# A change to a kernel

A Trainium2 kernel in raw Bass. Each change is traced through the code before it is run; then its result is given, and at the end why.

## The inputs

From the reference program:

~~~python
kernel_name = 'mk_adaln_attn_ffn_d1_seqx_r8_4a5e8a'
~~~

The reference program's inputs, by name, type and shape:

~~~text
x: float32 [32, 32, 256]
cond_2048: float32 [32, 256]
L0_cond_W_ih: float32 [256, 768]
L0_cond_W_hh: float32 [256, 768]
L0_cond_b_ih: float32 [768]
L0_cond_b_hh: float32 [768]
L0_attn_W_delta: float32 [256, 128]
L0_attn_W_dt: float32 [128, 256]
L0_attn_b_dt: float32 [256]
L0_attn_W_B: float32 [256, 16]
L0_attn_W_C: float32 [256, 16]
L0_attn_A_log: float32 [256, 16]
L0_attn_D: float32 [256]
L0_cond2_W_emb: float32 [256, 512]
L0_cond2_b_emb: float32 [512]
L0_cond2_g_norm: float32 [256]
L0_cond2_W_qkv: float32 [256, 768]
L0_cond2_g_q: float32 [16]
L0_cond2_g_k: float32 [16]
L0_cond2_W_out: float32 [256, 256]
L0_ffn_w1: float32 [1024, 256]
L0_ffn_b1: float32 [1024]
L0_ffn_ln_g: float32 [1024]
L0_ffn_ln_b: float32 [1024]
L0_ffn_w2: float32 [256, 1024]
L0_ffn_b2: float32 [256]
~~~

## The kernel

This version passes the check below. Parts that the changes do not touch are left out, as marked.

~~~python
from contextlib import ExitStack
import concourse.bass as bass
from concourse import mybir
F32 = mybir.dt.float32
BF16 = mybir.dt.bfloat16
ALU = mybir.AluOpType
ACT = mybir.ActivationFunctionType
AX = mybir.AxisListType
P = 128
B = 32
T = 32
D = 256
Q = D // P
N = 16
R = 128
TC = 4
NBLK = T // TC
STEP = Q * B
BLK = TC * STEP
W = STEP * N
PAD = TC
HEADS = 16
DH = D // HEADS
F = 1024
FK = F // P
TILES = B * T // P
MAGIC = 1.5 * 2.0 ** 23
EPS_Q, EPS_F = 1e-6, 1e-5
LEAST = 1e-5
def count(i, per, more):
    return i * per + more
def build(nc, t_in, out):
    with ExitStack() as ctx:
        def sb(name, shape, dt=F32):
            return ctx.enter_context(nc.sbuf_tensor(name, shape, dt))
        def pb(name, shape, dt=F32):
            return ctx.enter_context(nc.psum_tensor(name, shape, dt))
        def sem(name):
            return ctx.enter_context(nc.semaphore(name))
# ... lines 40 to 76 left out
        hg = sb("hg", [P, 2, TC, STEP])
# ... lines 78 to 89 left out
        delta_g = sb("delta_g", [P, 2, TC, STEP])
        u_g = sb("u_g", [P, 2, TC, STEP])
        decay = sb("decay", [P, 2, Q, N, 32])
        fed = sb("fed", [P, TC, Q, N, 32])
        kept = sb("kept", [P, Q, N, 32])
        state = sb("state", [P, 2, Q, N, 32])
        read = sb("read", [P, 2, TC, Q, N, 32])
        yT = sb("yT", [P, TC, Q, B])
        x2T = sb("x2T", [P, Q, B, PAD + T])
        banks = pb("banks", [P, 8, 512])
        gates = [banks[:, 0], banks[:, 1]]
# ... lines 101 to 104 left out
        unused_abs = kept[:].rearrange("p q n c -> p (q n c)")
        x2 = decay[:].rearrange("p k q n c -> p (k q n c)").rearrange("p (q c) -> p q c", q=Q)
        r1 = gi[:].rearrange("p t c -> p (t c)")
        sq = r1[:, 0:2048].rearrange("p (q c) -> p q c", q=Q)
# ... lines 109 to 126 left out
        xiT = w_hh[:].rearrange("p q j c -> p (q j c)")[:, 0:T * B].bitcast(BF16).rearrange("p (q c) -> p q c", q=Q)
        r4 = state[:].rearrange("p k q n c -> p (k q n c)")
        x_rnd = r4.rearrange("p (i c) -> p i c", i=TILES)
        x_int = w_ih[:].rearrange("p q c -> p (q c)")[:, 0:T * B].bitcast(BF16).rearrange("p (i c) -> p i c", i=TILES)
# ... lines 131 to 166 left out
        hg_ready = sem("hg_ready")
        dg_ready = sem("dg_ready")
        ug_ready = sem("ug_ready")
        dh_ready = sem("dh_ready")
        da_ready = sem("da_ready")
        decay_ready = sem("decay_ready")
        fed_ready = sem("fed_ready")
        kept_ready = sem("kept_ready")
        state_ready = sem("state_ready")
        read_ready = sem("read_ready")
        y_done = sem("y_done")
        yT_ready = sem("yT_ready")
        x2_ready = sem("x2_ready")
        stored = sem("stored")
        pad_ready = sem("pad_ready")
# ... lines 182 to 249 left out
        yt_psum = sem("yt_psum")
        yt_ready = sem("yt_ready")
        rt_psum = sem("rt_psum")
        res_ready = sem("res_ready")
        o_psum = sem("o_psum")
        out_ready = sem("out_ready")
        block = ctx.enter_context(nc.Block())
        LOADS_X = [(w_ih, "w_ih"), (cols, "cols")]
        LOADS = [(h_init, "h_init"), (ident, "ident"), (b_hn, "b_hn"), (w_hh, "w_hh"),
                 (w_delta, "w_delta"), (w_bc, "w_bc"), (w_dt, "w_dt"), (a_log, "a_log"), (eye, "eye")]
        LOADS_B = [(w_emb, "w_emb"), (mean_ones, "mean_ones"), (w_out, "w_out"),
                   (w_qkv, "w_qkv"), (head_ones, "head_ones")]
        PROJ = [(g, c0, cn) for c0, cn in ((0, 2 * TC * B), (256, 384), (640, 384)) for g in range(6)]
        AHEAD = 6
        PROJ_BANKS = ys + spare
        def projections(i, s):
            return range(AHEAD + 2 * s, AHEAD + 2 * s + 2) if i == 0 else range(AHEAD + 8 + s, AHEAD + 9 + s)
        DVE_TILES = ((0, 1), (4, 5))
        POOL_TILES = ((2, 3), (6, 7))
        def wait_normed(engine, i):
            half, n = i // 4, i % 2
            engine.wait_ge(yd_ready if i in DVE_TILES[half] else yp_ready, 2 * half + n + 1)
        @block.sync
        def _(sp):
            sp.dma_start(xT[:, :, 0:256], t_in["xT"][:, :, 0:256]).then_inc(loaded_x, 16)
            for tile, name in LOADS_X:
                sp.dma_start(tile[:], t_in[name]).then_inc(loaded_x, 16)
            for tile, name in LOADS:
                sp.dma_start(tile[:], t_in[name]).then_inc(loaded, 16)
            sp.dma_start(xT[:, :, 256:], t_in["xT"][:, :, 256:]).then_inc(loaded_xr, 16)
            sp.dma_start(w_raw, t_in["w12"]).then_inc(loaded_w, 16)
            for tile, name in LOADS_B:
                sp.dma_start(tile[:], t_in[name]).then_inc(loaded_b, 16)
            for tile, name in ((b1_all, "b1"), (ln_g_all, "ln_g"), (ln_b_all, "ln_b"), (b2_all, "b2")):
                sp.dma_start(tile[:], t_in[name].broadcast_to(list(tile.shape))).then_inc(loaded_b, 16)
            for i in range(TILES):
                sp.wait_ge(out_ready, i + 1)
                sp.dma_start(out[i * P:(i + 1) * P, :], outs[:, i, :]).then_inc(stored, 16)
            sp.wait_ge(stored, 16 * TILES)
        B_IH, B_HH, B_DT, D_SKIP, B_EMB, G_NORM, G_Q, G_K, EVEN = 0, 6, 12, 14, 16, 20, 22, 23, 24
        ALL_B = 16 * (len(LOADS_B) + 4)
        @block.tensor
        def _(pe):
            def project(k):
                g, c0, cn = PROJ[k]
                bank = PROJ_BANKS[k % 4]
                if k == AHEAD:
                    pe.wait_ge(loaded_xr, 16)
                if k >= 4:
                    pe.wait_ge(gi_sb, k - 3)
                for q in range(Q):
                    mm = pe.matmul(bank[:, 0:cn], w_ih[:, q, g * P:(g + 1) * P], xT[:, q, c0:c0 + cn],
                                   start=(q == 0), stop=(q == Q - 1))
                mm.then_inc(gi_psum, 1)
# ... lines 304 to 308 left out
            def gru(i, par, s):
                bank = gates[s % 2]
                if isinstance(i, int) and i == 0 and s == 0:
                    pe.wait_ge(gi_g, AHEAD)
                pe.matmul(bank[:, 0:3 * STEP], ident[:],
                          gi[:, bass.ds(i * TC + s, 1), 0:3 * STEP].rearrange("p o c -> p (o c)"),
                          start=True, stop=False)
                pe.wait_ge(h_ready, count(i, TC, s + 1))
                prev = hs[:, 1 - par, TC - 1] if s == 0 else hs[:, par, s - 1]
                for q in range(Q):
                    for j in range(4):
                        mm = pe.matmul(bank[32 * j:32 * j + 32, 0:3 * STEP], prev[:, q, :], w_hh[:, q, j, :],
                                       start=False, stop=(q == Q - 1))
                mm.then_inc(gates_ready, 1)
            def low_rank(i, par):
                bank = prep[1 - par]
                for q in range(Q):
                    pe.matmul(bank[:, 0:TC * 2 * N], w_bc[:, q, :], hs[:, 1 - par, :, q, :],
                              start=(q == 0), stop=(q == Q - 1))
                for q in range(Q):
                    mm = pe.matmul(bank[:, 384:512], w_delta[:, q, :], hs[:, 1 - par, :, q, :],
                                   start=(q == 0), stop=(q == Q - 1))
                mm.then_inc(low_psum, 1)
            def step_size(i, par):
                bank = prep[1 - par]
                pe.wait_ge(low_ready, count(i, 1, 0))
                pe.wait_ge(bc_ready, count(i, 1, 0))
                for q in range(Q):
                    mm = pe.matmul(bank[:, 128:384].rearrange("p (t q b) -> p t q b", t=TC, q=Q)[:, :, q, :],
                                   w_dt[:, q * P:(q + 1) * P], low[:], start=True, stop=True)
                mm.then_inc(v_psum, 1)
            def sum_states(i, par, s):
                bank = ys[1 - par]
                if s == 0:
                    pe.wait_ge(read_ready, count(i, 1, -1))
                    pe.wait_ge(read_pool, count(i, 3, -3))
                for n in range(s * N // TC, (s + 1) * N // TC):
                    mm = pe.matmul(bank[:, 0:BLK], ident[:],
                                   read[:, 1 - par, :, :, n, :].rearrange("p t q c -> p (t q) c"),
                                   start=(n == 0), stop=(n == N - 1))
                if s == TC - 1:
                    mm.then_inc(y_done, 1)
            def decay_rates(i, par, s):
                if s == 0:
                    pe.wait_ge(steps_ready, count(i, 4, -4))
                for q in range(Q):
                    pe.wait_ge(decay_ready, count(i, Q * TC, Q * s + q + 1 - 2 * Q * TC))
                    pe.matmul(spare[q][:], steps[:, par, s, q, :], rates[:, q].rearrange("p n c -> p (n c)"),
                              start=True, stop=True).then_inc(da_ready, 1)
            def modulation():
                pe.wait_ge(loaded_b, ALL_B)
                for c in range(2 * Q):
                    for q in range(Q):
                        pe.matmul(prep[1][:, c * B:(c + 1) * B], w_emb[:, q, c * P:(c + 1) * P], h_init[:, q, :],
                                  start=(q == 0), stop=(q == Q - 1))
                pe.wait_ge(wsum_ready, 4)
                for half in range(2):
                    mm = pe.matmul(prep[1][:, 4 * B:4 * B + 2], mean_ones[:], w_sum[:, half], start=(half == 0),
                                   stop=(half == 1))
                mm.then_inc(emb_psum, 1)
            def body(i, par, do_gru, do_prep, do_big, do_y):
                for s in range(TC):
                    if do_gru:
                        gru(i, par, s)
                    if isinstance(i, int) and i < 2:
                        for k in projections(i, s):
                            project(k)
                        if i == 1 and s == 0:
                            modulation()
                    if do_big and s == 0:
                        decay_rates(i, par, 0)
                    if do_y and s == 0:
                        sum_states(i, par, 0)
                    if s == 0 and do_prep:
                        if not do_gru:
                            pe.wait_ge(h_ready, T + 1)
                        low_rank(i, par)
                    if do_big and s + 1 < TC:
                        decay_rates(i, par, s + 1)
                    if s == 1 and do_prep:
                        step_size(i, par)
                    if do_y and s > 0:
                        sum_states(i, par, s)
            body(0, 0, True, False, False, False)
            body(1, 1, True, True, False, False)
            pe.wait_ge(gi_g, len(PROJ))
            pe.wait_ge(rates_ready, Q)
            with pe.Fori(1, NBLK // 2) as m:
                for par in range(2):
                    body(m * 2 + par, par, True, True, True, True)
            body(NBLK, 0, False, True, True, True)
            body(NBLK + 1, 1, False, False, True, True)
            body(NBLK + 2, 0, False, False, False, True)
            for n in range(2):
                for q in range(Q):
# ... lines 404 to 413 left out
            for c in range(2):
# ... lines 415 to 424 left out
                for half in range(Q):
                    pe.wait_ge(qksq_ready, 2 * c + half + 1)
                    for n in range(2):
                        mm = pe.matmul(banks[:, 4 + 2 * half + n], head_ones[:], sq[:, half, n * 512:(n + 1) * 512],
                                       start=True, stop=True)
                    mm.then_inc(qkss_psum, 1)
            pe.wait_ge(qkln_ready, 4)
# ... lines 432 to 438 left out
            def logits(i):
# ... lines 440 to 445 left out
                for half in range(Q):
                    for g in range(4):
                        for r in range(4):
                            c = i * P + 32 * r
                            mm = pe.matmul(banks[32 * r:32 * r + 32, 4 * (i % 2) + g, 64 * half:64 * half + 64],
                                           qT[32 * g:32 * g + 32, half, c:c + 32],
                                           k_split[32 * g:32 * g + 32, half, :, c:c + 32], start=True, stop=True)
                mm.then_inc(s_psum, 1)
            def values(i):
# ... lines 455 to 460 left out
                for half in range(Q):
                    for r in range(4):
                        for g in range(4):
                            f = half * P + 32 * g
                            mm = pe.matmul(banks[32 * g:32 * g + 32, 4 * (i % 2) + r, 64 * half:64 * half + 64],
                                           v_tok[32 * r:32 * r + 32, i, f:f + 32],
                                           p_of[32 * r:32 * r + 32, g, half, :], start=True, stop=True)
                mm.then_inc(pv_psum, 1)
            def project_out(i):
                pe.wait_ge(oT_ready, i + 1)
                for q in range(Q):
                    mm = pe.matmul(banks[:, 4 * (i % 2), 256:512], oT[:, i % 2, q, :], w_out[:, q, :],
                                   start=(q == 0), stop=(q == Q - 1))
                mm.then_inc(z_psum, 1)
# ... lines 475 to 481 left out
            def turn_x(i):
                if i % 4 == 0:
                    pe.wait_ge(xr2, i // 4 + 1)
                if i >= 2:
                    pe.wait_ge(xt_ready, i - 1)
                at = banks[:, 2 + i % 2, 0:P].bitcast(BF16)
                for q in range(Q):
                    mm = pe.transpose(at[:, q * P:(q + 1) * P], x_int[:, i, q * P:(q + 1) * P], ident_b[:])
                mm.then_inc(xt_psum, 1)
# ... lines 491 to 502 left out
            def turn_h(i):
                pe.wait_ge(yq2, i + 1)
                if i >= 2:
                    pe.wait_ge(yt_ready, i - 1)
                at = banks[:, i % 2].bitcast(BF16)
                for j in range(FK):
                    mm = pe.transpose(at[:, j * P:(j + 1) * P], y_int[:, i % 4, j * P:(j + 1) * P], ident_b[:])
                mm.then_inc(yt_psum, 1)
            def second_layer(i):
                pe.wait_ge(yt_ready, i + 1)
                if i >= 2:
                    pe.wait_ge(out_ready, i - 1)
                for j in range(FK):
                    mm = pe.matmul(banks[:, 2 + i % 2, 0:D], yiT[:, i % 4, j, :], w2i[:, j, :],
                                   start=(j == 0), stop=(j == FK - 1))
                mm.then_inc(o_psum, 1)
# ... lines 519 to 524 left out
        def _(act):
            def project(k):
                g, c0, cn = PROJ[k]
                act.wait_ge(gi_psum, k + 1)
                if k >= 4:
                    act.wait_ge(gi_g, k - 3)
                act.activation(giT[:, k % 4, 0:cn], PROJ_BANKS[k % 4][:, 0:cn], ACT.Identity,
                               bias=b_rzn[:, g:g + 1]).then_inc(gi_sb, 1)
# ... lines 533 to 538 left out
            def weight_sum(k):
                w, half = k // 2, k % 2
                if k == 0:
                    act.wait_ge(loaded_w, 16)
                else:
                    act.wait_ge(wsum_ready, k)
                act.activation(unused_abs, w_raw[:, w, half * 1024:(half + 1) * 1024], ACT.Abs,
                               accum_out=w_sum[:, half, w:w + 1]).then_inc(wsum_ready, 1)
            def gru_rz(i, s):
                act.wait_ge(gates_ready, count(i, TC, s + 1))
                act.activation(rz[:], gates[s % 2][:, 0:4 * B], ACT.Tanh, scale=0.5).then_inc(rz_ready, 1)
            def gru_n(i, s):
                act.wait_ge(npre_ready, count(i, TC, s + 1))
                act.activation(n_gate[:], n_pre[:], ACT.Tanh).then_inc(n_ready, 1)
            def exp_decay(i, s):
                for q in range(Q):
                    act.wait_ge(da_ready, count(i, Q * TC, Q * s + q + 1 - 2 * Q * TC))
                    if q == 0:
                        act.wait_ge(kept_ready, count(i, TC, s + 1 - 2 * TC))
                    act.activation(decay[:, s % 2, q].rearrange("p n c -> p (n c)"), spare[q][:], ACT.Exp,
                                   scale=-1.0).then_inc(decay_ready, 1)
            def copy_low(i, par):
                act.wait_ge(low_psum, count(i, 1, 0))
                act.activation(low[:], prep[1 - par][:, 384:512], ACT.Copy).then_inc(low_ready, 1)
                for q in range(Q):
                    to = x2T[:, q, :, bass.ds(i * TC + (PAD - TC), TC)].rearrange("p b t -> p t b")
                    act.activation(to, hs[:, 1 - par, :, q, :], ACT.Copy,
                                   scale=cols[:, D_SKIP + q:D_SKIP + q + 1]).then_inc(dh_ready, 1)
            def soft_exp(i, par):
                act.wait_ge(v_psum, count(i, 1, 0))
                for q in range(Q):
                    act.activation(sp_e[:, :, q, :],
                                   prep[1 - par][:, 128:384].rearrange("p (t q b) -> p t q b", t=TC, q=Q)[:, :, q, :],
                                   ACT.Exp, bias=cols[:, B_DT + q:B_DT + q + 1]).then_inc(spe_ready, 1)
            def soft_log(i, par):
                act.wait_ge(spm_ready, count(i, 1, 0))
                act.activation(sp_l[:], sp_e[:], ACT.Ln, bias=1.0).then_inc(spl_ready, 1)
            def spread_steps(i, par):
                act.wait_ge(delta_ready, count(i, 2, 0))
                if isinstance(i, int) and i == 1:
                    act.wait_ge(zeroed, 2)
                for j in range(4):
                    act.activation(steps[32 * j:32 * j + 32, 1 - par, :, :, 32 * j:32 * j + 32].rearrange("p t q b -> p (t q) b"),
                                   deltaT[32 * j:32 * j + 32].rearrange("p t q b -> p (t q) b"), ACT.Copy).then_inc(steps_ready, 1)
            def body(i, par, do_gru, do_prep, do_big):
                for s in range(TC):
                    if do_gru:
                        gru_rz(i, s)
                        gru_n(i, s)
                    if isinstance(i, int) and i < 2:
                        for k in projections(i, s):
                            project(k)
                    if isinstance(i, int) and i == 0 and s >= 2:
                        weight_sum(2 * s - 4)
                        weight_sum(2 * s - 3)
                    if do_big and s == 0:
                        exp_decay(i, 0)
                    if do_prep and s == 0:
                        copy_low(i, par)
                    if do_big and s + 1 < TC:
                        exp_decay(i, s + 1)
                    if do_prep and s == 1:
                        soft_exp(i, par)
                    if do_prep and s == 2:
                        soft_log(i, par)
                    if do_prep and s == 3:
                        spread_steps(i, par)
            body(0, 0, True, False, False)
            body(1, 1, True, True, False)
            with act.Fori(1, NBLK // 2) as m:
                for par in range(2):
                    body(m * 2 + par, par, True, True, True)
            body(NBLK, 0, False, True, True)
            body(NBLK + 1, 1, False, False, True)
            for q in range(Q):
                act.wait_ge(x2c_ready, q + 1)
# ... lines 615 to 639 left out
            def even_heads(i):
                act.wait_ge(pv_psum, i + 1)
                o_of = banks[:, 4 * (i % 2):4 * (i % 2) + 4, 0:128].rearrange("p r (h e c) -> p h e r c", h=Q, e=2)
                if i >= 2:
                    act.wait_ge(z_psum, i - 1)
                for half in range(Q):
                    act.activation(oT[:, i % 2, half].rearrange("p (r c) -> p r c", r=4), o_of[:, half, 0], ACT.Copy,
                                   scale=cols[:, EVEN:EVEN + 1]).then_inc(oe_ready, 1)
            def take_z(i):
                act.wait_ge(z_psum, i + 1)
                act.activation(z_tok[:, i], banks[:, 4 * (i % 2), 256:512], ACT.Copy).then_inc(zc_ready, 1)
                act.wait_ge(zc_ready, i + 1)
                if i >= 1:
                    act.wait_ge(zsq_ready, i)
                act.activation(x_rnd[:, 0], z_tok[:, i], ACT.Square, accum_out=st[:, 0, i:i + 1]).then_inc(zsq_ready, 1)
# ... lines 655 to 663 left out
            HALF = TILES // 2
# ... lines 665 to 671 left out
            def square(pair):
                for i in (2 * pair, 2 * pair + 1):
                    wait_normed(act, i)
                    if i >= 1:
                        act.wait_ge(ysq_ready, i)
                    act.activation(unused, h_act[:, i], ACT.Square, accum_out=st2[:, 3, i:i + 1]).then_inc(ysq_ready, 1)
            def scale_round(pair):
                act.wait_ge(ysc_ready, pair + 1)
                act.wait_ge(ymx_ready, 2 * pair + 2)
                for i in (2 * pair, 2 * pair + 1):
                    act.activation(h_act[:, i], h_act[:, i], ACT.Identity, scale=st2[:, 7, i:i + 1],
                                   bias=MAGIC).then_inc(yr_ready, 1)
            def copy_turned(pair):
                for i in (2 * pair, 2 * pair + 1):
                    act.wait_ge(yt_psum, i + 1)
                    act.activation(yiT[:, i % 4].rearrange("p j c -> p (j c)"), banks[:, i % 2].bitcast(BF16), ACT.Copy).then_inc(yt_ready, 1)
# ... lines 688 to 692 left out
        def _(dve):
            dve.wait_ge(loaded_x, 48)
            dve.tensor_tensor(b_rzn[:, 0:4], cols[:, B_IH:B_IH + 4], cols[:, B_HH:B_HH + 4], ALU.add).then_inc(bias_ready, 1)
            dve.tensor_copy(b_rzn[:, 4:6], cols[:, B_IH + 4:B_IH + 6]).then_inc(bias_ready, 1)
            def project(k):
                g, c0, cn = PROJ[k]
                dve.wait_ge(gi_sb, k + 1)
                at = (g if g < 4 else g + 2) * B
                dve.transpose(gi[:, c0 // B:(c0 + cn) // B, at:at + B],
                              giT[:, k % 4, 0:cn].rearrange("p (t b) -> p t b", b=B)).then_inc(gi_g, 1)
            dve.wait_ge(loaded, 16 * len(LOADS))
            dve.tensor_copy(hs[:, 1, TC - 1], h_init[:]).then_inc(h_ready, 1)
            dve.transpose(hg[:, 1, TC - 1, :], h_init[:].rearrange("p q b -> p (q b)")).then_inc(hg_ready, 1)
            dve.tensor_copy(gi[:, :, 2 * STEP:3 * STEP], b_hn[:].unsqueeze(1).broadcast_to([P, T, STEP])).then_inc(const_ready, 1)
            for k in range(AHEAD):
                project(k)
            def gru_mid(i, par, s):
                prev = hg[:, 1 - par, TC - 1] if s == 0 else hg[:, par, s - 1]
                dve.wait_ge(rz_ready, count(i, TC, s + 1))
                dve.scalar_tensor_tensor(r_hn[:], rz[:, 0:STEP], 1.0, gates[s % 2][:, 2 * STEP:3 * STEP], ALU.add,
                                         ALU.mult).then_inc(rhn_ready, 1)
                dve.tensor_scalar(z_rest[:], rz[:, STEP:2 * STEP], -0.5, 0.5, ALU.mult, ALU.add).then_inc(z_ready, 1)
                dve.wait_ge(hg_ready, count(i, TC, s + 1))
                dve.scalar_tensor_tensor(z_h2[:], rz[:, STEP:2 * STEP], 1.0, prev, ALU.add, ALU.mult).then_inc(z_ready, 1)
                dve.wait_ge(rhn_ready, count(i, TC, s + 1))
                dve.scalar_tensor_tensor(n_pre[:], r_hn[:], 0.5,
                                         gi[:, bass.ds(i * TC + s, 1), 3 * STEP:].rearrange("p o c -> p (o c)"),
                                         ALU.mult, ALU.add).then_inc(npre_ready, 1)
            def gru_end(i, par, s):
                dve.wait_ge(n_ready, count(i, TC, s + 1))
                dve.wait_ge(z_ready, count(i, 2 * TC, 2 * s + 2))
                dve.tensor_tensor(z_n[:], z_rest[:], n_gate[:], ALU.mult).then_inc(zn_ready, 1)
                if s == 0 and not (isinstance(i, int) and i < 2):
                    dve.wait_ge(v_psum, count(i, 1, -1))
                    dve.wait_ge(ug_ready, count(i, 1, -1))
                    dve.wait_ge(dh_ready, count(i, 2, -2))
                dve.wait_ge(zn_ready, count(i, TC, s + 1))
                dve.scalar_tensor_tensor(hg[:, par, s], z_h2[:], 0.5, z_n[:],
                                         ALU.mult, ALU.add).then_inc(hg_ready, 1)
                dve.wait_ge(hg_ready, count(i, TC, s + 2))
                dve.transpose(hs[:, par, s].rearrange("p q b -> p (q b)"), hg[:, par, s]).then_inc(h_ready, 1)
            def over_n(tile, s):
                return tile[:, s, :].rearrange("p (q c) -> p q c", q=Q).unsqueeze(2).broadcast_to([P, Q, N, 32])
            def states_of(par, s, which):
                at = 2 * N * s + N * which
                return bc[:, par, at:at + N].unsqueeze(1).broadcast_to([P, Q, N]).unsqueeze(3).broadcast_to([P, Q, N, 32])
            def feed(i, par, s):
                if s == 0:
                    dve.wait_ge(ug_ready, count(i, 1, -1))
                    dve.wait_ge(bc_ready, count(i, 1, -1))
                dve.wait_ge(state_ready, count(i, TC, s + 1 - 2 * TC))
                dve.tensor_tensor(fed[:, s], over_n(u_g[:, par], s), states_of(par, s, 0), ALU.mult).then_inc(fed_ready, 1)
            def keep(i, par, s):
                dve.wait_ge(decay_ready, count(i, Q * TC, Q * s + 2 * Q - 2 * Q * TC))
                dve.wait_ge(state_ready, count(i, TC, s - TC))
                dve.tensor_tensor(kept[:], decay[:, s % 2], state[:, (s + 1) % 2], ALU.mult).then_inc(kept_ready, 1)
            def read_out(i, par, s):
                dve.wait_ge(state_ready, count(i, TC, s + 1 - TC))
                dve.tensor_tensor(read[:, par, s], state[:, s % 2], states_of(par, s, 1), ALU.mult).then_inc(read_ready, 1)
            def turn_y(i, par):
                dve.wait_ge(y_done, count(i, 1, -1))
                if isinstance(i, int):
                    dve.wait_ge(x2_ready, i - 2)
                dve.transpose(yT[:].rearrange("p t q b -> p (t q b)"), ys[1 - par][:, 0:BLK]).then_inc(yT_ready, 1)
            def make_rates():
                dve.wait_ge(a_ready_s, 1)
                for q in range(Q):
                    dve.tensor_tensor(rates[:, q], a_pos[:, q].unsqueeze(2).broadcast_to([P, N, 32]),
                                      eye[:].unsqueeze(1).broadcast_to([P, N, 32]), ALU.mult).then_inc(rates_ready, 1)
            def set_up():
                dve.wait_ge(emb_psum, 1)
                for c in range(2 * Q):
                    dve.tensor_scalar(mod[:, c], prep[1][:, c * B:(c + 1) * B], cols[:, B_EMB + c:B_EMB + c + 1], None,
                                      ALU.add).then_inc(emb_taken, 1)
                dve.tensor_scalar(w_scale[:], prep[1][:, 4 * B:4 * B + 2], 1.0 / F, LEAST, ALU.mult, ALU.max).then_inc(emb_taken, 1)
                dve.wait_ge(emb_taken, 5)
                for q in range(Q):
                    dve.tensor_scalar(mod[:, q], mod[:, q], 1.0, cols[:, G_NORM + q:G_NORM + q + 1], ALU.add,
                                      ALU.mult).then_inc(mod_ready, 1)
                dve.reciprocal(w_inv[:], w_scale[:]).then_inc(winv_ready, 1)
# ... lines 773 to 776 left out
                for q in range(Q):
                    dve.tensor_tensor(w_out[:, q, q * P:(q + 1) * P], w_out[:, q, q * P:(q + 1) * P], ident[:], ALU.add).then_inc(small_ready, 1)
            def quantise_weight(step):
                for w, to in enumerate((w1i[:].rearrange("p q c -> p (q c)"), w2i[:].rearrange("p q c -> p (q c)"))):
                    if step == 0:
                        dve.wait_ge(winv_ready, 1)
                        op = dve.tensor_scalar(w_raw[:, w], w_raw[:, w], w_inv[:, w:w + 1], MAGIC, ALU.mult, ALU.add)
                    elif step == 1:
                        dve.wait_ge(wq_done, w + 1)
                        op = dve.tensor_scalar(w_raw[:, w], w_raw[:, w], -MAGIC, -1.0, ALU.add, ALU.max)
                    else:
                        dve.wait_ge(wq_done, w + 3)
                        op = dve.tensor_scalar(to, w_raw[:, w], 1.0, None, ALU.min)
                    op.then_inc(wq_done, 1)
            def body(i, par, do_gru, do_prep, do_big, do_y):
                if do_big:
                    feed(i, par, 0)
                for s in range(TC):
                    if do_gru:
                        gru_mid(i, par, s)
                    if do_prep and s == 2:
                        dve.wait_ge(spe_ready, count(i, 2, 0))
                        dve.tensor_scalar(sp_e[:], sp_e[:], 1e18, None, ALU.min).then_inc(spm_ready, 1)
                    if do_big and s + 1 < TC:
                        feed(i, par, s + 1)
                    if do_prep and s == 3:
                        dve.wait_ge(spl_ready, count(i, 1, 0))
                        for q in range(Q):
                            dve.scalar_tensor_tensor(
                                deltaT[:, :, q, :],
                                prep[1 - par][:, 128:384].rearrange("p (t q b) -> p t q b", t=TC, q=Q)[:, :, q, :],
                                cols[:, B_DT + q:B_DT + q + 1], sp_l[:, :, q, :], ALU.add, ALU.max).then_inc(delta_ready, 1)
                    if do_gru:
                        gru_end(i, par, s)
                    if do_prep and s == 3:
                        dve.wait_ge(delta_ready, count(i, 2, 0))
                        dve.transpose(delta_g[:, 1 - par].rearrange("p t c -> p (t c)"),
                                      deltaT[:].rearrange("p t q b -> p (t q b)")).then_inc(dg_ready, 1)
                    if isinstance(i, int) and i < 2:
                        for k in projections(i, s):
                            project(k)
                    if isinstance(i, int) and i == 0 and s == 3:
                        make_rates()
                    if isinstance(i, int) and i == 1:
                        if s == 0:
                            set_up()
                        else:
                            quantise_weight(s - 1)
                    if do_big:
                        keep(i, par, s)
                    if do_prep and s == 0:
                        dve.wait_ge(low_ready, count(i, 1, 0))
                        if not (isinstance(i, int) and i < 2):
                            dve.wait_ge(read_pool, count(i, 3, -3))
                        dve.transpose(bc[:, 1 - par], prep[1 - par][:, 0:TC * 2 * N]).then_inc(bc_ready, 1)
                    if do_big and s == 1:
                        read_out(i, par, 0)
                if do_y:
                    turn_y(i, par)
            body(0, 0, True, False, False, False)
            body(1, 1, True, True, False, False)
            dve.wait_ge(wq_done, 6)
            with dve.Fori(1, NBLK // 2) as m:
                for par in range(2):
                    body(m * 2 + par, par, True, True, True, True)
            body(NBLK, 0, False, True, True, True)
            body(NBLK + 1, 1, False, False, True, True)
            body(NBLK + 2, 0, False, False, False, True)
            dve.wait_ge(x2_ready, NBLK + 1)
            for q in range(Q):
                dve.tensor_tensor(x2[:, q].rearrange("p (b t) -> p b t", b=B), x2T[:, q, :, PAD:],
                                  xT[:, q].rearrange("p (t b) -> p b t", b=B), ALU.add).then_inc(x2c_ready, 1)
            dve.wait_ge(rt_psum, TILES)
            for h in range(2):
                dve.tensor_tensor(res[:, 4 * h:4 * h + 4], banks[:, 4 + 2 * h:6 + 2 * h].rearrange("p k (i c) -> p (k i) c", c=D),
                                  b2_all[:].unsqueeze(1).broadcast_to([P, 4, D]), ALU.add).then_inc(res_ready, 1)
            for q in range(Q):
                dve.wait_ge(xm_ready, q + 1)
                dve.wait_ge(rstd_ready, 1)
                dve.tensor_tensor(xn[:, q], xn[:, q], rstd, ALU.mult).then_inc(xr_ready, 1)
            for q in range(Q):
                dve.wait_ge(xr_ready, q + 1)
                shift = mod[:, Q + q].unsqueeze(2).broadcast_to([P, B, T])
                dve.tensor_tensor(xn[:, q].rearrange("p (b t) -> p b t", b=B), xn[:, q].rearrange("p (b t) -> p b t", b=B),
                                  shift, ALU.add).then_inc(xn_ready, 1)
            dve.wait_ge(small_ready, 6)
            for c in range(2):
# ... lines 864 to 873 left out
            def less_max(i):
                s_of = banks[:, 4 * (i % 2):4 * (i % 2) + 4, 0:128].rearrange("p g (h c) -> p g h c", c=32)
                dve.wait_ge(s_psum, i + 1)
                dve.tensor_reduce(mx[:, i].rearrange("p (g h) -> p g h", g=4), s_of, AX.X, ALU.max).then_inc(mx_ready, 1)
                dve.wait_ge(mx_ready, i + 1)
                dve.tensor_tensor(e_all[:, i].rearrange("p (g h c) -> p g h c", g=4, c=32), s_of,
                                  mx[:, i].rearrange("p (g h) -> p g h", g=4).unsqueeze(3).broadcast_to([P, 4, 4, 32]),
                                  ALU.subtract).then_inc(sub_ready, 1)
            def invert_sums(i):
                dve.wait_ge(exp_ready, i + 1)
                dve.tensor_reduce(den[:, i], e_all[:, i].rearrange("p (h c) -> p h c", c=32), AX.X, ALU.add).then_inc(den_ready, 1)
                dve.wait_ge(den_ready, i + 1)
                dve.reciprocal(den[:, i], den[:, i]).then_inc(inv_ready, 1)
            def turn_probs(i):
                dve.wait_ge(p_ready, i + 1)
                if i >= 4:
                    dve.wait_ge(pv_psum, i - 3)
                dve.transpose(pT[:, i % 4], e_all[:, i]).then_inc(pT_ready, 1)
            def odd_heads(i):
                dve.wait_ge(oe_ready, 2 * i + 2)
                o_of = banks[:, 4 * (i % 2):4 * (i % 2) + 4, 0:128].rearrange("p r (h e c) -> p h e r c", h=Q, e=2)
                for half in range(Q):
                    to = oT[:, i % 2, half].rearrange("p (r c) -> p r c", r=4)
                    last = dve.scalar_tensor_tensor(to, o_of[:, half, 1], cols[:, EVEN + 1:EVEN + 2], to, ALU.mult, ALU.add)
                last.then_inc(oT_ready, 1)
            def largest_z(i):
                dve.wait_ge(zc_ready, i + 1)
                dve.tensor_reduce(st[:, 1, i:i + 1], z_tok[:, i], AX.X, ALU.max, apply_absolute_value=True).then_inc(zmx_ready, 1)
            AFTER = 2
            for i in range(TILES):
# ... lines 904 to 918 left out
            dve.wait_ge(zmx_ready, TILES)
            dve.tensor_scalar(st[:, 2], st[:, 0], 1.0 / D, EPS_F, ALU.mult, ALU.add).then_inc(c0, 1)
            dve.wait_ge(c0p, 1)
            dve.tensor_tensor(st[:, 4], st[:, 1], st[:, 3], ALU.mult).then_inc(c0, 1)
# ... lines 923 to 930 left out
            for i in range(TILES):
                dve.tensor_scalar(x_rnd[:, i], z_tok[:, i], st[:, 7, i:i + 1], MAGIC, ALU.mult, ALU.add).then_inc(xr1, 1)
                if i % 4 == 3:
                    dve.wait_ge(xr1, i + 1)
                    dve.tensor_scalar(x_int[:, i - 3:i + 1], x_rnd[:, i - 3:i + 1], -MAGIC, None, ALU.add).then_inc(xr2, 1)
            for i in range(TILES):
                dve.wait_ge(h_psum, i + 1)
                k = 4 + 2 * (i % 2)
                dve.scalar_tensor_tensor(h_act[:, i], banks[:, k:k + 2].rearrange("p k c -> p (k c)"), st[:, 6, i:i + 1],
                                         b1_all[:], ALU.mult, ALU.add).then_inc(hb_ready, 1)
            def two(k, pair):
                return st2[:, k, 2 * pair:2 * pair + 2]
            def moments(half):
# ... lines 944 to 952 left out
                dve.tensor_scalar(st2[:, 0, tiles[0]:tiles[-1] + 1], mv[:, tiles[0]:tiles[-1] + 1, 1], EPS_F, None,
                                  ALU.add).then_inc(var_ready, 1)
            def normalise_for_pool(half):
                dve.wait_ge(rv_ready, half + 1)
                for i in POOL_TILES[half]:
                    dve.tensor_scalar(h_act[:, i], h_act[:, i], mv[:, i, 0:1], st2[:, 1, i:i + 1], ALU.subtract,
                                      ALU.mult).then_inc(xh_ready, 1)
            def normalise(half):
                for k, i in enumerate(DVE_TILES[half]):
                    dve.scalar_tensor_tensor(h_act[:, i], h_act[:, i], mv[:, i, 0:1], ln_g_all[:], ALU.subtract,
                                             ALU.mult).then_inc(yg_ready, 1)
                for k, i in enumerate(DVE_TILES[half]):
                    dve.wait_ge(yg_ready, 2 * half + k + 1)
                    dve.scalar_tensor_tensor(h_act[:, i], h_act[:, i], st2[:, 1, i:i + 1], ln_b_all[:], ALU.mult,
                                             ALU.add).then_inc(yd_ready, 1)
            def largest(pair):
                for i in (2 * pair, 2 * pair + 1):
                    wait_normed(dve, i)
                    dve.tensor_reduce(st2[:, 4, i:i + 1], h_act[:, i], AX.X, ALU.max, apply_absolute_value=True).then_inc(ymx_ready, 1)
            def mean_square(pair):
                dve.wait_ge(ysq_ready, 2 * pair + 2)
                dve.tensor_scalar(two(3, pair), two(3, pair), 1.0 / F, EPS_F, ALU.mult, ALU.add).then_inc(ms_ready, 1)
            def token_scales(pair):
                dve.wait_ge(rm_ready, pair + 1)
                dve.wait_ge(ymx_ready, 2 * pair + 2)
                dve.tensor_tensor(two(4, pair), two(4, pair), two(5, pair), ALU.mult).then_inc(yq1, 1)
                dve.wait_ge(yq1, 4 * pair + 1)
                dve.tensor_scalar(two(4, pair), two(4, pair), LEAST, None, ALU.max).then_inc(yq1, 1)
                dve.wait_ge(yq1, 4 * pair + 2)
                dve.reciprocal(two(7, pair), two(4, pair)).then_inc(yq1, 1)
                dve.tensor_scalar(two(6, pair), two(4, pair), 1.0 / 127.0, w_scale[:, 1:2], ALU.mult, ALU.mult).then_inc(yq1, 1)
                dve.wait_ge(yq1, 4 * pair + 4)
                dve.scalar_tensor_tensor(two(7, pair), two(7, pair), 127.0, two(5, pair), ALU.mult, ALU.mult).then_inc(ysc_ready, 1)
            def to_integers(pair):
                for i in (2 * pair, 2 * pair + 1):
                    dve.wait_ge(yr_ready, i + 1)
                    if i >= 4:
                        dve.wait_ge(yt_psum, i - 3)
                    dve.tensor_scalar(y_int[:, i % 4], h_act[:, i], -MAGIC, None, ALU.add).then_inc(yq2, 1)
            def finish(pair):
                for i in (2 * pair, 2 * pair + 1):
                    dve.wait_ge(o_psum, i + 1)
                    dve.scalar_tensor_tensor(outs[:, i], banks[:, 2 + i % 2, 0:D], st2[:, 6, i:i + 1], res[:, i], ALU.mult,
                                             ALU.add).then_inc(out_ready, 1)
            for step, which in ((moments, 0), (normalise_for_pool, 0), (normalise, 0), (largest, 0),
                                (moments, 1), (mean_square, 0), (normalise_for_pool, 1), (largest, 1), (token_scales, 0),
                                (mean_square, 1), (normalise, 1), (token_scales, 1), (to_integers, 0), (largest, 2),
                                (mean_square, 2), (to_integers, 1), (finish, 0), (token_scales, 2), (largest, 3),
                                (finish, 1), (mean_square, 3), (to_integers, 2), (token_scales, 3), (finish, 2),
                                (to_integers, 3), (finish, 3)):
                step(which)
        @block.gpsimd
        def _(pool):
            for s in range(TC):
                pool.memset(state[:, 1, :, s * (N // TC):(s + 1) * (N // TC)], 0.0).then_inc(state_ready, 1)
            for par in range(2):
                pool.memset(steps[:, par], 0.0).then_inc(zeroed, 1)
            pool.memset(read[:, 1, 0], 0.0).then_inc(read_ready, 1)
            for s in range(1, TC):
                pool.memset(read[:, 1, s], 0.0).then_inc(read_pool, 1)
            for q in range(Q):
                pool.memset(decay[:, 1, q], 0.0).then_inc(decay_ready, 1)
            for h in range(2):
                pool.memset(state[:, 0, h, 0:1], 0.0).then_inc(kept_ready, 1)
            pool.memset(half_m[:], -0.5).then_inc(pad_ready, 1)
            pool.memset(x2T[:, :, :, 0:PAD], 0.0).then_inc(pad_ready, 1)
            pool.wait_ge(pad_ready, 2)
            def add_fed(i, par, s):
                pool.wait_ge(kept_ready, count(i, TC, s + 3 - 2 * TC))
                pool.wait_ge(fed_ready, count(i, TC, s + 1 - 2 * TC))
                if s == 2:
                    pool.wait_ge(read_ready, count(i, 1, 0))
                pool.tensor_tensor(state[:, s % 2], kept[:], fed[:, s], ALU.add).then_inc(state_ready, 1)
            def read_out(i, par, s):
                if s == 1:
                    pool.wait_ge(bc_ready, count(i, 1, -1))
                pool.wait_ge(state_ready, count(i, TC, s + 1 - TC))
                c = bc[:, par, 2 * N * s + N:2 * N * s + 2 * N].unsqueeze(1).broadcast_to([P, Q, N])
                pool.tensor_tensor(read[:, par, s], state[:, s % 2], c.unsqueeze(3).broadcast_to([P, Q, N, 32]),
                                   ALU.mult).then_inc(read_pool, 1)
            def body(i, par, do_prep, do_big, do_y):
                if do_big:
                    add_fed(i, par, 0)
                    add_fed(i, par, 1)
                    read_out(i, par, 1)
                    add_fed(i, par, 2)
                    read_out(i, par, 2)
                if do_prep:
                    pool.wait_ge(dg_ready, count(i, 1, 0))
                    pool.tensor_tensor(u_g[:, 1 - par], delta_g[:, 1 - par], hg[:, 1 - par], ALU.mult).then_inc(ug_ready, 1)
                if do_big:
                    add_fed(i, par, 3)
                    read_out(i, par, 3)
                if do_y:
                    pool.wait_ge(yT_ready, count(i, 1, -1))
                    pool.wait_ge(dh_ready, count(i, 2, -4))
                    to = x2T[:, :, :, bass.ds(i * TC + (PAD - 3 * TC), TC)].rearrange("p q b t -> p (q b) t")
                    pool.tensor_tensor(to, yT[:].rearrange("p t q b -> p (q b) t"), to, ALU.add).then_inc(x2_ready, 1)
            body(1, 1, True, False, False)
            with pool.Fori(1, NBLK // 2) as m:
                for par in range(2):
                    body(m * 2 + par, par, True, True, True)
            body(NBLK, 0, True, True, True)
            body(NBLK + 1, 1, False, True, True)
            body(NBLK + 2, 0, False, False, True)
            for q in range(Q):
                pool.wait_ge(x2c_ready, q + 1)
                pool.tensor_tensor(xn[:, q].rearrange("p (b t) -> p b t", b=B), x2[:, q].rearrange("p (b t) -> p b t", b=B),
                                   mod[:, q].unsqueeze(2).broadcast_to([P, B, T]), ALU.mult).then_inc(xm_ready, 1)
            for i in range(TILES):
                pool.wait_ge(inv_ready, i + 1)
                e_of = e_all[:, i].rearrange("p (h c) -> p h c", c=32)
                pool.tensor_tensor(e_of, e_of, den[:, i].unsqueeze(2).broadcast_to([P, HEADS, 32]), ALU.mult).then_inc(p_ready, 1)
            pool.wait_ge(c0, 1)
            pool.tensor_tensor(st[:, 3], st[:, 2], half_m[:], ALU.pow).then_inc(c0p, 1)
            def inverse_roots(done, n, ready, from_row, to_row, at):
                pool.wait_ge(done, n)
                pool.tensor_tensor(st2[:, to_row, at], st2[:, from_row, at], half_m[:, at], ALU.pow).then_inc(ready, 1)
            def of_variances(half):
                inverse_roots(var_ready, half + 1, rv_ready, 0, 1, slice(half * TILES // 2, (half + 1) * TILES // 2))
            def of_squares(pair):
                inverse_roots(ms_ready, pair + 1, rm_ready, 3, 5, slice(2 * pair, 2 * pair + 2))
            def gain_and_bias(n):
                i = (POOL_TILES[0] + POOL_TILES[1])[n]
                pool.wait_ge(xh_ready, n + 1)
                pool.tensor_tensor(h_act[:, i], h_act[:, i], ln_g_all[:], ALU.mult).then_inc(pg_ready, 1)
                pool.wait_ge(pg_ready, n + 1)
                pool.tensor_tensor(h_act[:, i], h_act[:, i], ln_b_all[:], ALU.add).then_inc(yp_ready, 1)
            for step, which in ((of_variances, 0), (gain_and_bias, 0), (gain_and_bias, 1), (of_variances, 1), (of_squares, 0),
                                (gain_and_bias, 2), (of_squares, 1), (gain_and_bias, 3), (of_squares, 2), (of_squares, 3)):
                step(which)
def lay_out(inputs):
# ... lines 1085 to 1087 left out
    def rows(w):
        return w.reshape(-1, P, w.shape[1]).transpose(1, 0, 2)
    def columns(v):
        return v.reshape(-1, P).T
    return {
# ... lines 1093 to 1098 left out
        "cols": np.concatenate([columns(g[k]) for k in ("L0_cond_b_ih", "L0_cond_b_hh", "L0_attn_b_dt", "L0_attn_D", "L0_cond2_b_emb",
                                                          "L0_cond2_g_norm")]
                               + [np.tile(g["L0_cond2_g_q"], P // DH)[:, None], np.tile(g["L0_cond2_g_k"], P // DH)[:, None],
# ... lines 1102 to 1110 left out
        "eye": np.tile(np.eye(32, dtype=np.float32), (4, 1)),
    }
def kernel(**inputs):
    import numpy as np
    import concourse.bacc as bacc
    from concourse.bass_utils import run_bass_kernel_spmd
    nc = bacc.Bacc("TRN2", target_bir_lowering=False, num_devices=1)
    arrays = {f"in_{k}": np.ascontiguousarray(v) for k, v in lay_out(inputs).items()}
    t_in = {k[3:]: nc.dram_tensor(k, a.shape, mybir.dt.from_np(a.dtype), kind="ExternalInput").ap()
            for k, a in arrays.items()}
    out = nc.dram_tensor("out_0", (B * T, D), F32, kind="ExternalOutput").ap()
    build(nc, t_in, out)
    r = run_bass_kernel_spmd(nc, [arrays], core_ids=[0])
    return r.results[0]["out_0"].reshape(B, T, D)
~~~

## The check

Each version is built for the chip and then run in the instruction-level simulator with its race detector on. The run must end, and the outputs must be finite and agree with the reference within bounds. A version can fail by a data race, a semaphore race, a deadlock, NaN or inf, wrong values, a read of memory that it has not written, or a refusal by the build. The simulator fills memory that was never written with NaN and refuses most reads of bytes that still belong to an earlier tile.

## Change 1, to the kernel above

~~~diff
--- before.py
+++ after.py
@@ -262,6 +262,7 @@
         PROJ = [(g, c0, cn) for c0, cn in ((0, 2 * TC * B), (256, 384), (640, 384)) for g in range(6)]
         AHEAD = 6
         PROJ_BANKS = ys + spare
+        SUM_FROM = (0, 0, 3, 8, N)
         def projections(i, s):
             return range(AHEAD + 2 * s, AHEAD + 2 * s + 2) if i == 0 else range(AHEAD + 8 + s, AHEAD + 9 + s)
         DVE_TILES = ((0, 1), (4, 5))
@@ -339,10 +340,10 @@
                 mm.then_inc(v_psum, 1)
             def sum_states(i, par, s):
                 bank = ys[1 - par]
-                if s == 0:
+                if s == 1:
                     pe.wait_ge(read_ready, count(i, 1, -1))
                     pe.wait_ge(read_pool, count(i, 3, -3))
-                for n in range(s * N // TC, (s + 1) * N // TC):
+                for n in range(SUM_FROM[s], SUM_FROM[s + 1]):
                     mm = pe.matmul(bank[:, 0:BLK], ident[:],
                                    read[:, 1 - par, :, :, n, :].rearrange("p t q c -> p (t q) c"),
                                    start=(n == 0), stop=(n == N - 1))
@@ -377,8 +378,6 @@
                             modulation()
                     if do_big and s == 0:
                         decay_rates(i, par, 0)
-                    if do_y and s == 0:
-                        sum_states(i, par, 0)
                     if s == 0 and do_prep:
                         if not do_gru:
                             pe.wait_ge(h_ready, T + 1)
@@ -751,9 +750,12 @@
                 dve.tensor_tensor(read[:, par, s], state[:, s % 2], states_of(par, s, 1), ALU.mult).then_inc(read_ready, 1)
             def turn_y(i, par):
                 dve.wait_ge(y_done, count(i, 1, -1))
-                if isinstance(i, int):
-                    dve.wait_ge(x2_ready, i - 2)
+                dve.wait_ge(x2_ready, count(i, 1, -1))
                 dve.transpose(yT[:].rearrange("p t q b -> p (t q b)"), ys[1 - par][:, 0:BLK]).then_inc(yT_ready, 1)
+                dve.wait_ge(yT_ready, count(i, 1, -1))
+                dve.wait_ge(dh_ready, count(i, 2, -4))
+                to = x2T[:, :, :, bass.ds(i * TC + (PAD - 3 * TC), TC)].rearrange("p q b t -> p (q b) t")
+                dve.tensor_tensor(to, yT[:].rearrange("p t q b -> p (q b) t"), to, ALU.add).then_inc(x2_ready, 1)
             def make_rates():
                 dve.wait_ge(a_ready_s, 1)
                 for q in range(Q):
@@ -812,6 +814,8 @@
                         dve.wait_ge(delta_ready, count(i, 2, 0))
                         dve.transpose(delta_g[:, 1 - par].rearrange("p t c -> p (t c)"),
                                       deltaT[:].rearrange("p t q b -> p (t q b)")).then_inc(dg_ready, 1)
+                        dve.wait_ge(dg_ready, count(i, 1, 0))
+                        dve.tensor_tensor(u_g[:, 1 - par], delta_g[:, 1 - par], hg[:, 1 - par], ALU.mult).then_inc(ug_ready, 1)
                     if isinstance(i, int) and i < 2:
                         for k in projections(i, s):
                             project(k)
@@ -842,7 +846,7 @@
             body(NBLK, 0, False, True, True, True)
             body(NBLK + 1, 1, False, False, True, True)
             body(NBLK + 2, 0, False, False, False, True)
-            dve.wait_ge(x2_ready, NBLK + 1)
+            dve.wait_ge(x2_ready, NBLK + 2)
             for q in range(Q):
                 dve.tensor_tensor(x2[:, q].rearrange("p (b t) -> p b t", b=B), x2T[:, q, :, PAD:],
                                   xT[:, q].rearrange("p (t b) -> p b t", b=B), ALU.add).then_inc(x2c_ready, 1)
@@ -1003,6 +1007,10 @@
                 step(which)
         @block.gpsimd
         def _(pool):
+            for q in range(Q):
+                pool.memset(decay[:, 1, q, 0:1], 0.0).then_inc(decay_ready, 1)
+            for h in range(2):
+                pool.memset(state[:, 0, h, 0:1], 0.0).then_inc(kept_ready, 1)
             for s in range(TC):
                 pool.memset(state[:, 1, :, s * (N // TC):(s + 1) * (N // TC)], 0.0).then_inc(state_ready, 1)
             for par in range(2):
@@ -1010,12 +1018,9 @@
             pool.memset(read[:, 1, 0], 0.0).then_inc(read_ready, 1)
             for s in range(1, TC):
                 pool.memset(read[:, 1, s], 0.0).then_inc(read_pool, 1)
-            for q in range(Q):
-                pool.memset(decay[:, 1, q], 0.0).then_inc(decay_ready, 1)
-            for h in range(2):
-                pool.memset(state[:, 0, h, 0:1], 0.0).then_inc(kept_ready, 1)
             pool.memset(half_m[:], -0.5).then_inc(pad_ready, 1)
             pool.memset(x2T[:, :, :, 0:PAD], 0.0).then_inc(pad_ready, 1)
+            pool.memset(yT[:], 0.0).then_inc(x2_ready, 1)
             pool.wait_ge(pad_ready, 2)
             def add_fed(i, par, s):
                 pool.wait_ge(kept_ready, count(i, TC, s + 3 - 2 * TC))
@@ -1030,31 +1035,19 @@
                 c = bc[:, par, 2 * N * s + N:2 * N * s + 2 * N].unsqueeze(1).broadcast_to([P, Q, N])
                 pool.tensor_tensor(read[:, par, s], state[:, s % 2], c.unsqueeze(3).broadcast_to([P, Q, N, 32]),
                                    ALU.mult).then_inc(read_pool, 1)
-            def body(i, par, do_prep, do_big, do_y):
-                if do_big:
-                    add_fed(i, par, 0)
-                    add_fed(i, par, 1)
-                    read_out(i, par, 1)
-                    add_fed(i, par, 2)
-                    read_out(i, par, 2)
-                if do_prep:
-                    pool.wait_ge(dg_ready, count(i, 1, 0))
-                    pool.tensor_tensor(u_g[:, 1 - par], delta_g[:, 1 - par], hg[:, 1 - par], ALU.mult).then_inc(ug_ready, 1)
-                if do_big:
-                    add_fed(i, par, 3)
-                    read_out(i, par, 3)
-                if do_y:
-                    pool.wait_ge(yT_ready, count(i, 1, -1))
-                    pool.wait_ge(dh_ready, count(i, 2, -4))
-                    to = x2T[:, :, :, bass.ds(i * TC + (PAD - 3 * TC), TC)].rearrange("p q b t -> p (q b) t")
-                    pool.tensor_tensor(to, yT[:].rearrange("p t q b -> p (q b) t"), to, ALU.add).then_inc(x2_ready, 1)
-            body(1, 1, True, False, False)
+            def body(i, par):
+                add_fed(i, par, 0)
+                add_fed(i, par, 1)
+                read_out(i, par, 1)
+                add_fed(i, par, 2)
+                read_out(i, par, 2)
+                add_fed(i, par, 3)
+                read_out(i, par, 3)
             with pool.Fori(1, NBLK // 2) as m:
                 for par in range(2):
-                    body(m * 2 + par, par, True, True, True)
-            body(NBLK, 0, True, True, True)
-            body(NBLK + 1, 1, False, True, True)
-            body(NBLK + 2, 0, False, False, True)
+                    body(m * 2 + par, par)
+            body(NBLK, 0)
+            body(NBLK + 1, 1)
             for q in range(Q):
                 pool.wait_ge(x2c_ready, q + 1)
                 pool.tensor_tensor(xn[:, q].rearrange("p (b t) -> p b t", b=B), x2[:, q].rearrange("p (b t) -> p b t", b=B),
~~~

### Trace

1. The hunks in order.
 a. `SUM_FROM = (0, 0, 3, 8, N)`: split of the 16 n-matmuls over s.
 b. `sum_states`: waits on `read_ready` and `read_pool` move from s=0 to s=1; the n range changes; bank `ys[1 - par]`.
 c. PE body: the s=0 call goes.
 d. `turn_y`: waits on `x2_ready` every trip and takes over the x2T addition (`yT_ready`, `dh_ready`, `x2_ready`).
 e. DVE body: the `u_g` product moves in from Pool (`dg_ready`, `ug_ready`).
 f. The final DVE wait becomes `NBLK + 2`.
 g. Pool set-up: the `decay_ready` and `kept_ready` memsets come first, the decay one smaller; a new memset of `yT` increments `x2_ready`.
 h. The Pool body loses u_g, the x2T addition, and the waits on `dg_ready`, `yT_ready`, `dh_ready`; the calls for i=1 and i=10 go.

2. Sum split. NBLK = 32/4 = 8. s=1 covers n 0..2, s=2 3..7, s=3 8..15: 16 in all, `start` at n=0 and `stop` at n=15. PE still calls it under `if do_y and s > 0`, and `y_done` follows s=3. Values are complete once per trip.

3. Do the moved waits still cover the reads? At i=2 they need `read_ready` 1 and `read_pool` 3: the memsets of `read[:, 1]`. At i=5 they need 4 and 12. `read_ready` equals i' after `read_out(i')`, and `read_pool` equals 3i', so trip 4 is covered. No matmul reads `read` before s=1.

4. Did the s=0 wait protect something else, such as `low_rank` overwriting `prep[1 - par]`? With a GRU, PE waits at s=0 for `h_ready` 4i+1, which is `gru_end(i-1, 3)`, after DVE's deltaT read of trip i-2; that read itself followed `spl_ready`, hence ACT's read. At i=8, `h_ready` T+1 does the same. `ys[1 - par]` is overwritten two trips later, under `read_ready` ≥ i+1, and that read-out stands after `turn_y(i)` on DVE, whose queue is strict FIFO by the Trainium skill's TensorE page. No hole appears.

5. `x2_ready` counts. The yT memset gives 1. `turn_y(2)` waits for count(2,1,-1)=1, `turn_y(3)` for 2, `turn_y(10)` for 9. Trips 2..10 add 9, so the last value is 10 = NBLK + 2, which the final wait asks for. Can DVE's increments meet the first wait in place of Pool's? No: DVE's first increment is behind that wait. The transpose likewise cannot overtake the yT memset.

6. yT hazards on DVE. Transpose(i) makes `yT_ready` i-1, and the addition waits for exactly i-1, so the same-engine read-after-write has a wait. Transpose(i+1) waits for `x2_ready` i, the addition of trip i. Both directions hold.

7. x2T columns: the slice starts at 4i-8. At i=2 it is 0..3, the pad zeroed by Pool; at i=3 it is 4..7, written by `copy_low(1)` and covered by `dh_ready` 2; at i=10 it is 32..35, `dh_ready` 16 from eight copies of two. ACT in trip i writes 4i..4i+3, which is disjoint from 4i-8..4i-5.

8. Is DVE ordered after the pad memset, given that it increments `pad_ready` and DVE waits for no such semaphore? Pool waits `pad_ready` 2 before `add_fed(2, 0)`, which increments `state_ready` to 5; DVE's `keep(2, 1)` waits for count(2,4,1-4)=5, and it precedes `turn_y(2)`. An explicit chain exists, so no reliance on completion order between Q7 cores is needed.

9. u_g on DVE. `dg_ready` is i after trip i's transpose, and the wait is count(i,1,0)=i. `hg[:, 1 - par]` is block i-1, whose last write was waited for inside `gru_end(i-1, 3)`. Rewriting `u_g[:, 1 - par]` needs `feed(i-1, s)` finished: `feed(i, 3)`, issued at s=2, waits `state_ready` 4i-4, which is `add_fed(i-1, 3)`, itself after `fed_ready`. `feed(i+1, 0)` waits `ug_ready` i. The rewrite of hg at the next s=0 waits for it as well. Three fp32 SBUF operands, all starting at partition 0: legal, and no different-quadrant inputs.

10. Waits lost with Pool's blocks. Pool's `yT_ready` wait used to put `read_out(i+1, s)` after PE's sum of trip i, which reads `read[:, 1 - par]`, the buffer that trip i+1 rewrites. Is that write now unordered? `add_fed(i+1, 0)` waits `kept_ready` 4(i+1)-5, which is exactly `keep(i+1, 0)`: `kept_ready` after `keep(i, s)` is 2+4(i-2)+s+1 = 4i+s-5. That keep follows `turn_y(i)` on DVE, which waited `y_done` for the sum of trip i. The write remains behind the sum. bc is guarded by `read_pool` 3i-3 on DVE.

11. State on Pool: `add_fed(i+1, 0)` rewrites `state[:, 0]` after `read_out(i, 2)`: `add_fed(i, 3)` follows that read-out on the queue and raises `state_ready` to 4i, `keep(i+1, 0)` waits for 4i, and `add_fed(i+1, 0)` waits for that keep's `kept_ready`. DVE's readers of state are covered by `kept_ready`, and by `read_ready` at s=2.

12. Set-up order. `decay_ready` 1 and 2 still come from Pool: ACT's first `exp_decay` waits `kept_ready` 1, whose memset follows both decay memsets on Pool, so ACT's increments cannot mix in. The bytes of `decay[:, 1]` no longer zeroed are first read by `keep(2, 1)`, after `exp_decay(2, 1)` writes them all. `state[:, 0]` is fully written by `add_fed(2, 0)`; `state[:, 1]` zeros are waited for by `keep(2, 0)` at `state_ready` 4.

13. Can the new waits form a cycle? `turn_y(i)` waits for PE's s=3 sum, which needs h from `gru_end(i, 2)`, decay from `exp_decay(i, 2)` (needs `keep(i, 0)`), and Pool's `read_out(i-1, 3)` (needs `keep(i-1, 3)`). All precede `turn_y(i)` in DVE order. Waits on `ug_ready` and `x2_ready` now meet DVE's own earlier instructions or the first memset. No cycle.

14. The tail: Pool goes from `read_out(9, 3)` to `x2c_ready`, which DVE raises after all nine sums, so a reused buffer is not entered early. Lines 101-104 and 109-126 are left out; an alias of yT used early cannot be excluded, nor is one shown.

15. Weighing: every count agrees and no fault was found. The riskiest access is Pool's write of `read[:, par, s]` without its `yT_ready` wait, closed by `pool.wait_ge(kept_ready, count(i, TC, s + 3 - 2 * TC))`. The forecast is that the check is passed.

Verdict before the run: it passes the check (chance of passing: 89 in 100).

### Result

The version passed the check.

## Why change 1 passed

A near version failed with a semaphore race:

~~~text
SemaphoreRace: Activation (I-1665) waits for semaphore $136 kept_ready >= 2, which can be met by Pool (I-3165) (incremented it to 2) and also by DVE (I-2379) (incremented it to 3): on hardware the wait may pass after either.
~~~

From that version to this one:

~~~diff
--- before.py
+++ after.py
@@ -1008,4 +1008,8 @@
         @block.gpsimd
         def _(pool):
+            for q in range(Q):
+                pool.memset(decay[:, 1, q, 0:1], 0.0).then_inc(decay_ready, 1)
+            for h in range(2):
+                pool.memset(state[:, 0, h, 0:1], 0.0).then_inc(kept_ready, 1)
             for s in range(TC):
                 pool.memset(state[:, 1, :, s * (N // TC):(s + 1) * (N // TC)], 0.0).then_inc(state_ready, 1)
@@ -1015,8 +1019,4 @@
             for s in range(1, TC):
                 pool.memset(read[:, 1, s], 0.0).then_inc(read_pool, 1)
-            for q in range(Q):
-                pool.memset(decay[:, 1, q], 0.0).then_inc(decay_ready, 1)
-            for h in range(2):
-                pool.memset(state[:, 0, h, 0:1], 0.0).then_inc(kept_ready, 1)
             pool.memset(half_m[:], -0.5).then_inc(pad_ready, 1)
             pool.memset(x2T[:, :, :, 0:PAD], 0.0).then_inc(pad_ready, 1)
~~~

The weak place is the start of the scan. `exp_decay(2, 1)` on ACT waits `kept_ready` 2, a count meant for Pool's second set-up memset. DVE's `keep(2, 0)` raises the same semaphore. If that keep may run before the second memset, ACT's wait can be met by either increment; the message states this rule.

In the kernel before change 1, Pool's u_g product came after all the memsets, and `feed(2, 0)` waited for its `ug_ready` 1. Change 1 moves u_g to DVE, so that link is lost.

The near version's memsets ran state first and kept later. There `keep(2, 0)` had `dve.wait_ge(state_ready, count(i, TC, s - TC))`, which is 4, and `decay_ready` 4. The second reaches back only through ACT's `kept_ready` 1 to the first kept memset. The second kept memset stayed unordered with the keep. By the counts, the message's Pool increment to 2 and DVE increment to 3 are these two.

Here both `kept_ready` memsets precede the four `state_ready` memsets on Pool, so `state_ready` 4 puts both before the keep. The decay memsets also lead, so ACT's `kept_ready` 1 covers them. The simulator accepted this order; no run of it on a chip is shown.

The trace in hindsight. The counts in steps 2 to 13 recompute as printed.

Step 12 came nearest. It closed `decay_ready` and quoted `keep(2, 0)` at `state_ready` 4, but only for the zeros. It did not ask whether DVE's first `kept_ready` increment, to 3, could meet ACT's wait for 2. Step 10 listed what Pool's lost `yT_ready` wait had ordered, but the set-up order once carried by Pool's `ug_ready` was left out. Step 15's riskiest access was therefore not the one the near run exposes.

Step 14 rested on left-out lines about an alias of yT; this run showed no fault from one.

To carry over. When work moves off an engine, check whether its semaphore also ordered that engine's set-up increments before another engine's increments of the same semaphore; for each early wait, name every instruction that can reach its count.
